# A change to a kernel

A Trainium2 kernel in Tile. Each change is traced through the code before it is run; then its result is given, and at the end why.

## The inputs

From the reference program:

~~~python
kernel_name = 'mk_gnn_resnorm_d1_gnn_r8_62d724'
~~~

The reference program's inputs, by name, type and shape:

~~~text
x: float32 [8192, 256]
src: int32 [131072]
dst: int32 [131072]
edge_attr_64: float32 [131072, 64]
L0_gnn_w_e: float32 [64, 256]
L0_gnn_b_e: float32 [256]
L0_gnn_w1: float32 [256, 256]
L0_gnn_b1: float32 [256]
L0_gnn_w2: float32 [256, 256]
L0_gnn_b2: float32 [256]
L0_gnn_bn1_g: float32 [256]
L0_gnn_bn1_b: float32 [256]
L0_gnn_in_w: float32 [768, 256]
L0_gnn_in_b: float32 [768]
L0_gnn_out_w: float32 [256, 256]
L0_gnn_out_b: float32 [256]
L0_gnn_bn2_g: float32 [256]
L0_gnn_bn2_b: float32 [256]
L0_gnn_m_w1: float32 [256, 512]
L0_gnn_m_b1: float32 [512]
L0_gnn_m_w2: float32 [512, 256]
L0_gnn_m_b2: float32 [256]
L0_gnn_bn3_g: float32 [256]
L0_gnn_bn3_b: float32 [256]
~~~

## The kernel

This version passes the check below.

~~~python
from contextlib import ExitStack
import concourse.bass as bass
import concourse.tile as tile
from concourse import mybir
from concourse.bass import ds
from concourse.masks import make_identity
from concourse._compat import with_exitstack
FP = mybir.dt.float32
I32 = mybir.dt.int32
AF = mybir.ActivationFunctionType
ALU = mybir.AluOpType
AX = mybir.AxisListType
PSUM = bass.MemoryType.PSUM
DRAM = bass.MemoryType.DRAM
PE = mybir.EngineType.PE
P = 128
N, C, E, ED, H, NPG = 8192, 256, 131072, 64, 4, 32
DH = C // H
KC = C // P
BE = 1024
NB = E // BE
NH = 4
WN = P // NH
TJ = BE // NH // P
TB = NH * TJ
NPB = N // NB
WB = 160
WL = 48
CH = 512
NCH = N // CH
BPC = NB // NCH
TN = CH // P
GT = P // NPG
NX = 20
ND = 2
NS = 10
XH = 256
AGG_ROWS = N + 2 * P
TE = 8
RS = 1.0 / (1.0 + 1e-5) ** 0.5
LN_EPS = 1e-5
LATER = -1.0
VECS = ["b1", "b2", "bn1_g", "bn1_b", "in_b", "out_b", "bn2_g", "bn2_b", "m_b1", "m_b2", "bn3_g", "bn3_b"]
@with_exitstack
def gnn_kernel(ctx: ExitStack, tc: tile.TileContext, x, src, dst, edge_attr, w, out):
    nc = tc.nc
    const = ctx.enter_context(tc.tile_pool(name="const", bufs=1))
    dram = ctx.enter_context(tc.tile_pool(name="dram", bufs=1, space=DRAM))
    srcd = const.tile([P, ND * NH, TJ], I32, name="srcd")
    for b in range(ND):
        (nc.sync, nc.scalar)[b].dma_start(
            srcd[:, b * NH : (b + 1) * NH, :], src[b * BE : (b + 1) * BE].rearrange("(g p j) -> p g j", p=P, j=TJ)
        )
    ident = const.tile([P, P], FP, name="ident")
    make_identity(nc, ident)
    iota_n = const.tile([P, WB], FP, name="iota_n")
    nc.gpsimd.iota(iota_n, pattern=[[1, WB]], base=0, channel_multiplier=0, allow_small_or_imprecise_dtypes=True)
    iota_p = const.tile([P, 1], FP, name="iota_p")
    nc.gpsimd.iota(iota_p, pattern=[[0, 1]], base=0, channel_multiplier=1, allow_small_or_imprecise_dtypes=True)
    eps_t = const.tile([P, 1], FP, name="eps_t")
    nc.vector.memset(eps_t, LN_EPS)
    sel = const.tile([P, P], FP, name="sel")
    nc.vector.memset(sel, 0.0)
    for h in range(2):
        nc.vector.memset(sel[h * ED : h * ED + 1, :], 1.0)
    xb = dram.tile([N, C], FP, name="xb")
    agg = dram.tile([AGG_ROWS, C], FP, name="agg")
    srci = const.tile([P, NB, TB], I32, name="srci")
    rel = const.tile([P, NB, TB], FP, name="rel")
    wrow = const.tile([P, NB], FP, name="wrow")
    width = const.tile([1, 1], I32, name="width")
    we = const.tile([P, C], FP, name="we")
    be = const.tile([P, C], FP, name="be")
    w1 = const.tile([P, KC, C], FP, name="w1")
    w2 = const.tile([P, KC, C], FP, name="w2")
    mw1 = const.tile([P, KC, 2 * C], FP, name="mw1")
    mw2 = const.tile([P, 2 * KC, C], FP, name="mw2")
    inT = const.tile([P, KC, 3 * C], FP, name="inT")
    outT = const.tile([P, KC, C], FP, name="outT")
    nrows = sum(w[v].shape[0] // P for v in VECS)
    vec = const.tile([P, nrows], FP, name="vec")
    col = {}
    r = 0
    for v in VECS:
        n = w[v].shape[0] // P
        col[v] = (r, n)
        r += n
    def v_(name, i=0, n=1):
        return vec[:, col[name][0] + i : col[name][0] + i + n]
    bd = const.tile([P, TN, H, GT, NPG], FP, name="bd")
    s1 = const.tile([P, KC], FP, name="s1")
    s2 = const.tile([P, KC], FP, name="s2")
    s3 = const.tile([P, KC], FP, name="s3")
    s12 = const.tile([P, KC], FP, name="s12")
    cA = const.tile([P, KC], FP, name="cA")
    c3 = const.tile([P, KC], FP, name="c3")
    fast = ExitStack()
    epool = fast.enter_context(tc.tile_pool(name="edge", bufs=1))
    npool = fast.enter_context(tc.tile_pool(name="node", bufs=1))
    pps = fast.enter_context(tc.tile_pool(name="fast_ps", bufs=1, space=PSUM))
    def bank():
        return pps.tile([P, CH], FP, name="at", tag="at", bufs=2)
    def bank2():
        return pps.tile([P, 2, CH], FP, name="pe", tag="pe", bufs=2)
    xs_of = {}
    def gather(b):
        xs = epool.tile([P, NH, TJ, C], FP, name="xs", tag="xs", bufs=4)
        for h in range(NH):
            for j in range(TJ):
                idx = srcd[:, b * NH + h, j : j + 1] if b < ND else srci[:, b, h * TJ + j : h * TJ + j + 1]
                nc.gpsimd.indirect_dma_start(
                    out=xs[:, h, j, :],
                    out_offset=None,
                    in_=x if b < NX else xb[:, :],
                    in_offset=bass.IndirectOffsetOnAxis(ap=idx, axis=0),
                )
        xs_of[b] = xs
    ea_of = {}
    def load_edges(b):
        if b % 2:
            return
        ea = epool.tile([P, 2, NH, TJ * ED], FP, name="ea", tag="ea", bufs=2)
        nc.sync.dma_start(
            ea.rearrange("p s h d -> p (s h) d"),
            edge_attr[b * BE : (b + 2) * BE, :].rearrange("(g p j) d -> p g (j d)", p=P, j=TJ),
        )
        for s in range(2):
            ea_of[b + s] = ea[:, s]
    gather(0)
    load_edges(0)
    gather(1)
    load_edges(2)
    eaT_of = {}
    def edge_transpose(b):
        ea = ea_of.pop(b)
        tp = pps.tile([P, NH, P], FP, name="tp", tag="sm", bufs=1)
        for h in range(NH):
            nc.tensor.transpose(tp[:, h, :], ea[:, h, :], ident)
        eaT = epool.tile([P, NH, P], FP, name="eaT", tag="eaT", bufs=2)
        nc.scalar.copy(eaT, tp)
        eaT_of[b] = eaT
    with tc.tile_pool(name="setup", bufs=1) as sp:
        srci_r = npool.tile([P, BE], I32, name="srci_r", tag="y")
        dsti_r = npool.tile([P, BE], I32, name="dsti_r", tag="h1")
        nc.sync.dma_start(srci_r, src.rearrange("(s e) -> s e", s=NB))
        nc.sync.dma_start(dsti_r, dst.rearrange("(s e) -> s e", s=NB))
        for h in range(2):
            nc.scalar.dma_start(we[h * ED : (h + 1) * ED, :], w["w_e"])
        nc.scalar.dma_start(be, w["b_e"][None, :].to_broadcast([P, C]))
        in_r = npool.tile([P, 3 * KC, C], FP, name="in_r", tag="m1")
        out_r = npool.tile([P, KC, C], FP, name="out_r", tag="vn")
        nc.scalar.dma_start(in_r, w["in_w"].rearrange("(o p) c -> p o c", p=P))
        vec_r = npool.tile([nrows, P], FP, name="vec_r", tag="pr")
        for v in VECS:
            r, n = col[v]
            nc.sync.dma_start(vec_r[r : r + n, :], w[v].rearrange("(r p) -> r p", p=P))
        nc.scalar.dma_start(out_r, w["out_w"].rearrange("(o p) c -> p o c", p=P))
        edge_transpose(0)
        edge_transpose(1)
        srcf = npool.tile([P, NH, P, TJ], FP, name="srcf", tag="zT")
        nc.vector.tensor_copy(srcf.rearrange("s h p j -> s (h p j)"), srci_r)
        for h in range(NH):
            ps = bank()[:, : TJ * NB].rearrange("p (j s) -> p j s", j=TJ)
            for j in range(TJ):
                nc.tensor.transpose(ps[:, j, :], srcf[:, h, :, j], ident)
            nc.vector.tensor_copy(srci[:, :, h * TJ : (h + 1) * TJ].rearrange("p s j -> p j s"), ps)
        nc.vector.memset(bd, 0.0)
        def turned(rows, cols, no):
            for o in range(no):
                ps = bank()[:, : KC * P].rearrange("p (k n) -> p k n", k=KC)
                for k in range(KC):
                    nc.tensor.transpose(ps[:, k, :], rows[:, o, k * P : (k + 1) * P], ident)
                nc.scalar.copy(cols[:, :, o * P : (o + 1) * P], ps)
        turned(in_r, inT, 3 * KC)
        ps = bank()[:, :nrows]
        nc.tensor.transpose(ps, vec_r, ident[:nrows, :nrows])
        nc.vector.tensor_copy(vec, ps)
        for s, g in ((s1, "bn1_g"), (s2, "bn2_g"), (s3, "bn3_g")):
            nc.vector.tensor_scalar(s, v_(g, 0, KC), RS, None, ALU.mult)
        nc.vector.tensor_add(s12, s1, s2)
        t1 = sp.tile([P, KC], FP, name="t1")
        t2 = sp.tile([P, KC], FP, name="t2")
        nc.vector.tensor_mul(t1, s1, v_("b2", 0, KC))
        nc.vector.tensor_mul(t2, s2, v_("out_b", 0, KC))
        nc.vector.tensor_add(t1, t1, v_("bn1_b", 0, KC))
        nc.vector.tensor_add(t2, t2, v_("bn2_b", 0, KC))
        nc.vector.tensor_add(cA, t1, t2)
        t3 = sp.tile([P, KC], FP, name="t3")
        nc.vector.tensor_mul(t3, s3, v_("m_b2", 0, KC))
        nc.vector.tensor_add(c3, t3, v_("bn3_b", 0, KC))
        turned(out_r, outT, KC)
        dstf = npool.tile([P, NH, P, TJ], FP, name="dstf", tag="oT")
        nc.vector.tensor_copy(dstf.rearrange("s h p j -> s (h p j)"), dsti_r)
        dst3 = dstf.rearrange("s h p j -> s h (p j)")
        lo = sp.tile([P, NH], FP, name="lo")
        hi = sp.tile([P, NH], FP, name="hi")
        nc.vector.tensor_reduce(lo, dst3, AX.X, ALU.min)
        nc.vector.tensor_reduce(hi, dst3, AX.X, ALU.max)
        nc.vector.tensor_sub(dst3, dst3, lo[:, :, None].to_broadcast([P, NH, BE // NH]))
        for h in range(NH):
            ps = bank()[:, : TJ * NB].rearrange("p (j s) -> p j s", j=TJ)
            for j in range(TJ):
                nc.tensor.transpose(ps[:, j, :], dstf[:, h, :, j], ident)
            nc.vector.tensor_copy(rel[:, :, h * TJ : (h + 1) * TJ].rearrange("p s j -> p j s"), ps)
        base = sp.tile([P, 1], FP, name="base")
        nc.vector.tensor_scalar(base, iota_p, float(NPB), float(-WL), ALU.mult, ALU.add)
        over = sp.tile([P, 3, NH], FP, name="over")
        nc.vector.tensor_sub(over[:, 0, :], hi, lo)
        nc.vector.tensor_scalar(over[:, 0, :], over[:, 0, :], float(WN - 1), None, ALU.subtract)
        nc.vector.tensor_scalar(lo, lo, base, None, ALU.subtract)
        nc.vector.tensor_scalar(over[:, 1, :], lo, -1.0, None, ALU.mult)
        nc.vector.tensor_scalar(over[:, 2, :], hi, base, float(WB - 1), ALU.subtract, ALU.subtract)
        worst = sp.tile([P, 1], FP, name="worst")
        nc.vector.tensor_reduce(worst, over.rearrange("p a h -> p (a h)"), AX.X, ALU.max)
        lo2 = npool.tile([P, NH, WN], FP, name="lo2", tag="qk")
        nc.vector.tensor_copy(lo2, lo[:, :, None].to_broadcast([P, NH, WN]))
        iota_w = sp.tile([P, 1], FP, name="iota_w")
        nc.vector.tensor_copy(iota_w, iota_p)
        for h in range(1, NH):
            step = sp.tile([P, 1], FP, name="step", tag="step", bufs=2)
            nc.vector.tensor_scalar(step, iota_p, float(h * WN), float(-WN), ALU.is_ge, ALU.mult)
            nc.vector.tensor_add(iota_w, iota_w, step)
        ps = bank()[:, : 2 * NB].rearrange("p (i s) -> p i s", i=2)
        nc.tensor.transpose(ps[:, 0, :], lo2.rearrange("p h n -> p (h n)"), ident)
        nc.tensor.transpose(ps[:, 1, :], worst.to_broadcast([P, P]), ident)
        nc.vector.tensor_scalar(wrow, ps[:, 0, :], iota_w, None, ALU.add)
        widthf = sp.tile([1, 1], FP, name="widthf")
        nc.vector.tensor_reduce(widthf, ps[0:1, 1, :], AX.X, ALU.max)
        nc.vector.tensor_scalar(widthf, widthf, 0.0, None, ALU.max)
        nc.vector.tensor_copy(width, widthf)
    def attention(n0, st, pool, bank, bank2):
        xn = st["xn"] = pool.tile([P, TN, C], FP, name="xn", tag="xn", bufs=4)
        nc.sync.dma_start(xn, x[ds(n0, CH), :].rearrange("(t p) c -> p t c", p=P))
        xT = st["xT"] = pool.tile([P, KC, CH], FP, name="xT", tag="xT", bufs=4)
        hA = st["hA"] = pool.tile([P, KC, CH], FP, name="hA", tag="hA", bufs=4)
        for k in range(KC):
            ps = bank()
            for t in range(TN):
                nc.tensor.transpose(ps[:, t * P : (t + 1) * P], xn[:, t, k * P : (k + 1) * P], ident)
            nc.scalar.copy(xT[:, k, :], ps)
            nc.scalar.activation(
                hA[:, k, :], xT[:, k, :], AF.Identity, scale=s12[:, k : k + 1], bias=cA[:, k : k + 1]
            )
        yield 0.9
        qk = pool.tile([P, 2 * KC, CH], FP, name="qk", tag="qk")
        for o in range(2 * KC):
            ps = bank()
            for k in range(KC):
                nc.tensor.matmul(
                    ps, inT[:, k, o * P : (o + 1) * P], xT[:, k, :], start=(k == 0), stop=(k == KC - 1)
                )
            nc.scalar.activation(qk[:, o, :], ps, AF.Identity, bias=v_("in_b", o))
            yield 1.7
        vn = pool.tile([P, TN, C], FP, name="vn", tag="vn")
        for t0 in range(0, TN, 2):
            ps = bank()
            for t in range(t0, t0 + 2):
                for k in range(KC):
                    nc.tensor.matmul(
                        ps[:, (t - t0) * C : (t - t0 + 1) * C],
                        xT[:, k, t * P : (t + 1) * P],
                        inT[:, k, 2 * C :],
                        start=(k == 0),
                        stop=(k == KC - 1),
                    )
            nc.vector.tensor_copy(vn[:, t0 : t0 + 2, :].rearrange("p t c -> p (t c)"), ps)
            st["v"] = t0 + 2 == TN
            yield 1.7
        pr = pool.tile([P, TN, H, NPG], FP, name="pr", tag="pr")
        for hh in range(H // 2):
            two = bank2()
            for t in range(TN):
                for s in range(2):
                    a = t * P
                    nc.tensor.matmul(
                        two[:, s, a : a + P],
                        qk[s * DH : (s + 1) * DH, hh, a : a + P],
                        qk[s * DH : (s + 1) * DH, KC + hh, a : a + P],
                        start=True,
                        stop=True,
                    )
            two4 = two.rearrange("p s (t k) -> p s t k", t=TN)
            for g in range(GT):
                q = slice(g * NPG, (g + 1) * NPG)
                nc.scalar.copy(pr[q, :, 2 * hh : 2 * hh + 2, :].rearrange("p t s k -> p s t k"), two4[q, :, :, q])
        yield 1.8
        prf = pr.rearrange("p t h k -> p (t h k)")
        pr3 = pr.rearrange("p t h k -> p (t h) k")
        mx = pool.tile([P, TN * H], FP, name="mx", tag="mx")
        nc.vector.tensor_reduce(mx, pr3, AX.X, ALU.max)
        nc.vector.tensor_sub(pr3, pr3, mx[:, :, None].to_broadcast([P, TN * H, NPG]))
        nc.scalar.activation(prf, prf, AF.Exp, scale=1.0 / DH**0.5)
        sm = pool.tile([P, TN * H], FP, name="sm", tag="sm")
        nc.vector.tensor_reduce(sm, pr3, AX.X, ALU.add)
        nc.vector.reciprocal(sm, sm)
        nc.vector.tensor_mul(pr3, pr3, sm[:, :, None].to_broadcast([P, TN * H, NPG]))
        for g in range(GT):
            q = slice(g * NPG, (g + 1) * NPG)
            nc.vector.transpose(bd[q, :, :, g, :].rearrange("p t h q -> p (t h) q"), pr3[q])
        yield LATER
        oT = pool.tile([P, KC, CH], FP, name="oT", tag="oT")
        for k in range(KC):
            ps = bank()
            for t in range(TN):
                for s in range(2):
                    h = 2 * k + s
                    nc.tensor.matmul(
                        ps[s * DH : (s + 1) * DH, t * P : (t + 1) * P],
                        vn[:, t, h * DH : (h + 1) * DH],
                        bd[:, t, h].rearrange("p g q -> p (g q)"),
                        start=True,
                        stop=True,
                    )
            nc.scalar.activation(oT[:, k, :], ps, AF.Identity, bias=v_("in_b", 2 * KC + k))
        yield 1.8
        for o in range(KC):
            ps = bank()
            for k in range(KC):
                nc.tensor.matmul(
                    ps, outT[:, k, o * P : (o + 1) * P], oT[:, k, :], start=(k == 0), stop=(k == KC - 1)
                )
            nc.vector.scalar_tensor_tensor(
                hA[:, o, :], ps, s2[:, o : o + 1], hA[:, o, :], op0=ALU.mult, op1=ALU.add
            )
            yield 1.7
        st["done"] = True
    def dense(n0, st, pool, bank, t_a=0, t_z=TN, own=("h1", "m1", "zT", "y", "")):
        assert st["done"]
        nt = t_z - t_a
        cs, ts, part = slice(t_a * P, t_z * P), slice(t_a, t_z), nt / TN
        xn, tT, hA = st["xn"][:, ts, :], st["xT"][:, :, cs], st["hA"][:, :, cs]
        def layer(wt, nk, o, act):
            ps = bank()[:, : nt * P]
            for k in range(nk):
                nc.tensor.matmul(
                    ps, wt[:, k, o * P : (o + 1) * P], act[:, k, :], start=(k == 0), stop=(k == nk - 1)
                )
            return ps
        h1 = pool.tile([P, KC, nt * P], FP, name="h1", tag=own[0])
        for o in range(KC):
            nc.scalar.activation(h1[:, o, :], layer(w1, KC, o, tT), AF.Relu, bias=v_("b1", o))
            yield 1.7 * part
        for o in range(KC):
            nc.vector.scalar_tensor_tensor(
                hA[:, o, :], layer(w2, KC, o, h1), s1[:, o : o + 1], hA[:, o, :], op0=ALU.mult, op1=ALU.add
            )
            yield 1.7 * part
        m1 = pool.tile([P, 2 * KC, nt * P], FP, name="m1", tag=own[1])
        for o in range(2 * KC):
            nc.scalar.activation(m1[:, o, :], layer(mw1, KC, o, hA), AF.Relu, bias=v_("m_b1", o))
            yield 1.7 * part
        zT = pool.tile([P, KC, nt * P], FP, name="zT", tag=own[2])
        for o in range(KC):
            nc.scalar.activation(
                zT[:, o, :], hA[:, o, :], AF.Identity, scale=s3[:, o : o + 1], bias=c3[:, o : o + 1]
            )
        for o in range(KC):
            nc.vector.scalar_tensor_tensor(
                zT[:, o, :], layer(mw2, 2 * KC, o, m1), s3[:, o : o + 1], zT[:, o, :], op0=ALU.mult, op1=ALU.add
            )
            yield 3.4 * part
        y = pool.tile([P, nt, C], FP, name="y", tag=own[3])
        st6 = pool.tile([P, TN, 6], FP, name="st", tag="st" + own[4])
        mv = pool.tile([P, TN, 2], FP, name="mv", tag="mv" + own[4])
        for t2 in range(0, nt, 2):
            n2 = min(2, nt - t2)
            ps = bank()[:, : n2 * C].rearrange("p (t c) -> p t c", t=n2)
            for t in range(n2):
                for k in range(KC):
                    nc.tensor.transpose(
                        ps[:, t, k * P : (k + 1) * P], zT[:, k, (t2 + t) * P : (t2 + t + 1) * P], ident
                    )
            nc.vector.tensor_add(y[:, t2 : t2 + n2, :], ps, xn[:, t2 : t2 + n2, :])
        for t in range(nt):
            nc.vector.bn_stats(st6[:, t, :], y[:, t, :])
            nc.vector.bn_aggr(mv[:, t, :], st6[:, t, :])
        rstd = pool.tile([P, TN], FP, name="rstd", tag="rstd" + own[4])
        nc.scalar.activation(rstd[:, :nt], mv[:, :nt, 1], AF.Sqrt, bias=eps_t)
        nc.vector.reciprocal(rstd[:, :nt], rstd[:, :nt])
        for t in range(nt):
            nc.vector.tensor_scalar(
                y[:, t, :], y[:, t, :], mv[:, t, 0:1], rstd[:, t : t + 1], ALU.subtract, ALU.mult
            )
        nc.sync.dma_start(out[ds(n0 + t_a * P, nt * P), :].rearrange("(t p) c -> p t c", p=P), y)
        yield 0.9 * part
    chunk = [{} for _ in range(NCH)]
    msg_of, oh_of = {}, {}
    def edge_products(b):
        eaT, xs = eaT_of.pop(b), xs_of.pop(b)
        msg = epool.tile([P, NH, TJ, C], FP, name="msg", tag="msg", bufs=3)
        for h in range(0, NH, 2):
            pe = bank2().rearrange("p i (u c) -> p i u c", u=2)
            for u in range(2):
                for i in range(2):
                    rows = slice(i * ED, (i + 1) * ED)
                    nc.tensor.matmul(
                        pe[:, i, u, :], eaT[rows, h + u, :], we[rows, :],
                        start=(b >= NX or u == 0), stop=(b >= NX), skip_group_check=True,
                    )
            if b < NX:
                for u in range(2):
                    for i in range(2):
                        rows = slice(i * ED, (i + 1) * ED)
                        nc.tensor.matmul(
                            pe[:, i, u, :], sel[rows, :], be[rows, :], start=False, stop=True, skip_group_check=True
                        )
            n = 2 if b < NB - 1 else 1
            for u in range(0, 2, n):
                hs = slice(h + u, h + u + n)
                nc.vector.tensor_add(
                    msg[:, hs].rearrange("p u i c -> p i u c"), pe[:, :, u : u + n, :],
                    xs[:, hs].rearrange("p u i c -> p i u c"),
                )
                nc.scalar.activation(msg[:, hs], msg[:, hs], AF.Relu)
        msg_of[b] = msg
    def edge_hot(b):
        oh = oh_of[b] = epool.tile([P, TB, WN], FP, name="oh", tag="oh", bufs=2)
        nc.vector.tensor_tensor(
            oh,
            iota_n[:, None, :WN].to_broadcast([P, TB, WN]),
            rel[:, b, :, None].to_broadcast([P, TB, WN]),
            ALU.is_equal,
        )
    def edge_sums(blocks):
        pw = pps.tile([P, 2, C], FP, name="pw", tag="sm", bufs=1)
        for i, b in enumerate(blocks):
            msg, oh = msg_of.pop(b), oh_of.pop(b)
            for j in range(TJ):
                for h in range(NH):
                    nc.tensor.matmul(
                        pw[h * WN : (h + 1) * WN, i, :], oh[:, h * TJ + j, :], msg[:, h, j, :],
                        start=(j == 0), stop=(j == TJ - 1), skip_group_check=True,
                    )
        n = len(blocks)
        ws = epool.tile([P, 2, C], FP, name="ws", tag="ws", bufs=2)
        nc.scalar.copy(ws[:, :n], pw[:, :n])
        oh2 = epool.tile([P, 2, WB], FP, name="oh2", tag="oh2")
        for i, b in enumerate(blocks):
            nc.vector.tensor_scalar(oh2[:, i, :], iota_n, wrow[:, b : b + 1], None, ALU.is_equal)
        return blocks, ws, oh2
    def edge_place(blocks, ws, oh2):
        l2 = pps.tile([P, KC, C], FP, name="l2", tag="l2", bufs=1)
        last = len(blocks) - 1
        for i in range(last + 1):
            for k in range(KC):
                nc.tensor.matmul(
                    l2[:, k, i * NPB : i * NPB + WB], ws[:, i, k * P : (k + 1) * P], oh2[:, i, :],
                    start=(i == 0 and k == 0), stop=(i == last), skip_group_check=True,
                )
        n = blocks[0] * NPB - WL
        end = n + last * NPB + WB
        for c in range(max(n, 0) // CH, (min(end, N) - 1) // CH + 1):
            assert chunk[c]["v"]
            a, z = max(n, c * CH), min(end, (c + 1) * CH)
            xT = chunk[c]["xT"][:, :, a - c * CH : z - c * CH]
            nc.vector.tensor_add(xT, l2[:, :, a - n : z - n], xT)
    xp_of = {}
    def copy_x(i):
        k = CH // XH
        for c in range(k * i - k, k * i):
            if 0 <= c < N // XH:
                xp = xp_of.pop(c)
                nc.vector.tensor_add(xp, xp, be[:, None, :].to_broadcast([P, XH // P, C]))
                nc.sync.dma_start(xb[c * XH : (c + 1) * XH, :].rearrange("(p t) c -> p t c", p=P), xp)
        for c in range(k * i, k * i + k):
            if c < N // XH:
                xp = xp_of[c] = epool.tile([P, XH // P, C], FP, name="xp", tag="xp", bufs=2)
                nc.sync.dma_start(xp, x[c * XH : (c + 1) * XH, :].rearrange("(p t) c -> p t c", p=P))
    class Work:
        def __init__(self):
            self.streams, self.rest, self.turn, self.owed = ([], []), [0, 0], 0, 0.0
        def add(self, stream, gen):
            self.streams[stream].append(gen)
        def piece(self, i):
            gens = self.streams[i]
            while gens:
                t = next(gens[0], None)
                if t is not None:
                    return t
                gens.pop(0)
            return None
        def run(self, us):
            self.owed += us
            for i in range(2):
                self.rest[i] = max(self.rest[i] - 1, 0)
            while self.owed > 0:
                ready = [i for i in (self.turn, 1 - self.turn) if self.streams[i] and not self.rest[i]]
                if not ready:
                    break
                t = self.piece(ready[0])
                if t == LATER:
                    self.rest[ready[0]] = 2
                elif t is not None:
                    self.owed -= t
                    self.turn = 1 - ready[0]
            self.owed = min(self.owed, 2.0)
        def finish(self):
            while any(self.streams):
                self.run(1e9)
    work = Work()
    PER = 39.0 / BPC
    OTHER = ("vn", "qk", "oT", "pr", "o")
    parts = [
        (NCH - 2, 0, 2, OTHER), (NCH - 2, 2, 4, None), (NCH - 1, 0, 2, OTHER), (NCH - 1, 2, 3, None),
        (NCH - 1, 3, 4, OTHER),
    ]
    with tc.manual_schedule(engines={PE}):
        attends = [attention(c * CH, chunk[c], npool, bank, bank2) for c in range(NCH)]
        for g in attends[:2]:
            next(g)
        for g in attends[:3]:
            work.add(0, g)
        waiting = []
        def place(sums):
            edge_place(*sums)
            done = sums[0][-1]
            while parts:
                c, t_a, t_z, own = parts[0]
                if done < min((c * CH + t_z * P - 1 + WL) // NPB, NB - 1):
                    break
                parts.pop(0)
                d = dense(c * CH, chunk[c], npool, bank, t_a, t_z, *([own] if own else []))
                work.add(0 if own else 1, d)
        b = 0
        while b < NB:
            n = 2 if b < NB - NS else 1
            blocks = range(b, b + n)
            per = PER if n == 2 else 1.3 * PER
            for i in blocks:
                if i % 2 == 0 and i + 4 < NB:
                    load_edges(i + 4)
                if i + 2 < NB:
                    gather(i + 2)
                c, at = divmod(i, BPC)
                if at == 4 and 1 <= c < NCH - 1:
                    work.add(1, dense((c - 1) * CH, chunk[c - 1], npool, bank))
                if at == 6 and c != 1 and max(c + 2, 3) < NCH:
                    work.add(0, attends[max(c + 2, 3)])
            copy_x(b)
            if 4 <= b < 8:
                for i in blocks:
                    wt, name = ((w1, "w1"), (w2, "w2"), (mw1, "m_w1"), (mw2, "m_w2"))[i - 4]
                    nc.sync.dma_start(wt, w[name].rearrange("(k p) m -> p k m", p=P))
            edge_products(b)
            sums = edge_sums(waiting) if waiting else None
            waiting = list(blocks)
            if n == 2:
                edge_products(b + 1)
            work.run(n * per / 2)
            if n == 2:
                copy_x(b + 1)
            for i in blocks:
                edge_hot(i)
            for i in blocks:
                if i + 2 < NB:
                    edge_transpose(i + 2)
                if sums:
                    place(sums)
                    sums = None
            if b < NB - 1:
                work.run(n * per / 2)
            b += n
        work.run(2.0)
        sums = edge_sums(waiting)
        work.run(1.0)
        place(sums)
        work.finish()
    fast.close()
    wide = nc.values_load(width[0:1, 0:1])
    with tc.If(wide > 0):
        with tc.tile_pool(name="gen", bufs=1) as pool, tc.tile_pool(name="gen_ps", bufs=1, space=PSUM) as ps_pool:
            iota_g = pool.tile([P, P], FP, name="iota_g")
            nc.vector.tensor_copy(iota_g, iota_n[:, :P])
            before = pool.tile([P, P], FP, name="before")
            nc.vector.tensor_scalar(before, iota_g, iota_p, None, ALU.is_lt)
            spare = pool.tile([P, 1], FP, name="spare")
            nc.vector.tensor_scalar(spare, iota_p, float(AGG_ROWS - P), None, ALU.add)
            zeros = pool.tile([P, C], FP, name="zeros")
            nc.vector.memset(zeros, 0.0)
            nc.sync.dma_start(
                agg.rearrange("(p r) c -> p r c", p=P), zeros[:, None, :].to_broadcast([P, AGG_ROWS // P, C])
            )
            with tc.For_i(0, E, P * TE) as e0:
                ea = pool.tile([P, TE, ED], FP, name="gea")
                nc.sync.dma_start(ea, edge_attr[ds(e0, P * TE), :].rearrange("(p j) d -> p j d", j=TE))
                si = pool.tile([P, TE], I32, name="gsi")
                nc.sync.dma_start(si, src[ds(e0, P * TE)].rearrange("(p j) -> p j", j=TE))
                di = pool.tile([P, TE], I32, name="gdi")
                nc.sync.dma_start(di, dst[ds(e0, P * TE)].rearrange("(p j) -> p j", j=TE))
                df = pool.tile([P, TE], FP, name="gdf")
                nc.vector.tensor_copy(df, di)
                xs = pool.tile([P, TE, C], FP, name="gxs")
                for j in range(TE):
                    nc.gpsimd.indirect_dma_start(
                        out=xs[:, j, :],
                        out_offset=None,
                        in_=xb[:, :],
                        in_offset=bass.IndirectOffsetOnAxis(ap=si[:, j : j + 1], axis=0),
                    )
                for j in range(TE):
                    tp = ps_pool.tile([ED, P], FP, name="gtp", bufs=1)
                    nc.tensor.transpose(tp, ea[:, j, :], ident)
                    et = pool.tile([ED, P], FP, name="get", bufs=2)
                    nc.scalar.copy(et, tp)
                    pe = ps_pool.tile([P, C], FP, name="gpe", bufs=2)
                    nc.tensor.matmul(pe, et, we[:ED, :], start=True, stop=True)
                    msg = pool.tile([P, C], FP, name="gmsg", bufs=2)
                    nc.vector.tensor_add(msg, pe, xs[:, j, :])
                    nc.scalar.activation(msg, msg, AF.Relu)
                    d = df[:, j : j + 1]
                    pt = ps_pool.tile([P, P], FP, name="gpt", bufs=1)
                    nc.tensor.transpose(pt, d.to_broadcast([P, P]), ident)
                    same = pool.tile([P, P], FP, name="gsame", bufs=2)
                    nc.vector.tensor_scalar(same, pt, d, None, ALU.is_equal)
                    pw = ps_pool.tile([P, C], FP, name="gpw", bufs=2)
                    nc.tensor.matmul(pw, same, msg, start=True, stop=True)
                    ws = pool.tile([P, C], FP, name="gws", bufs=2)
                    nc.vector.tensor_copy(ws, pw)
                    dup = pool.tile([P, 4], FP, name="gdup", bufs=2)
                    scr = pool.tile([P, P], FP, name="gscr", bufs=2)
                    nc.vector.scalar_tensor_tensor(
                        scr, same, 1.0, before, op0=ALU.mult, op1=ALU.mult, accum_out=dup[:, 0:1]
                    )
                    nc.vector.tensor_scalar(dup[:, 1:2], dup[:, 0:1], 0.0, None, ALU.is_gt)
                    nc.vector.tensor_sub(dup[:, 2:3], spare, d)
                    nc.vector.tensor_mul(dup[:, 3:4], dup[:, 1:2], dup[:, 2:3])
                    wi = pool.tile([P, 1], I32, name="gwi", bufs=2)
                    nc.vector.tensor_add(wi, dup[:, 3:4], d)
                    nc.gpsimd.indirect_dma_start(
                        out=agg[:, :],
                        out_offset=bass.IndirectOffsetOnAxis(ap=wi[:, :1], axis=0),
                        in_=ws,
                        in_offset=None,
                        compute_op=ALU.add,
                    )
        with tc.tile_pool(name="gfin", bufs=1) as pool, tc.tile_pool(name="gfin_ps", bufs=1, space=PSUM) as ps_pool:
            def gbank():
                return ps_pool.tile([P, CH], FP, name="gat", tag="gat", bufs=4)
            def gbank2():
                return ps_pool.tile([P, 2, CH], FP, name="gat2", tag="gat2", bufs=2)
            with tc.For_i(0, N, CH) as n0:
                st = {}
                for _ in attention(n0, st, pool, gbank, gbank2):
                    pass
                tn = pool.tile([P, TN, C], FP, name="tn")
                nc.sync.dma_start(tn, agg[ds(n0, CH), :].rearrange("(t p) c -> p t c", p=P))
                for k in range(KC):
                    ps = gbank()
                    for t in range(TN):
                        nc.tensor.transpose(ps[:, t * P : (t + 1) * P], tn[:, t, k * P : (k + 1) * P], ident)
                    nc.vector.tensor_add(st["xT"][:, k, :], ps, st["xT"][:, k, :])
                for _ in dense(n0, st, pool, gbank):
                    pass
_WEIGHTS = ["w_e", "b_e", "w1", "b1", "w2", "b2", "bn1_g", "bn1_b", "in_w", "in_b", "out_w", "out_b",
            "bn2_g", "bn2_b", "m_w1", "m_b1", "m_w2", "m_b2", "bn3_g", "bn3_b"]
_INS = ["x", "src", "dst", "edge_attr_64"] + [f"L0_gnn_{n}" for n in _WEIGHTS]
def kernel(**inputs):
    import numpy as _np
    import concourse.bacc as _bacc
    from concourse.bass_utils import run_bass_kernel_spmd as _run
    nc = _bacc.Bacc("TRN2", target_bir_lowering=False, num_devices=1)
    arrays, args = {}, {}
    for name in _INS:
        a = _np.ascontiguousarray(inputs[name])
        arrays[f"in_{name}_dram"] = a
        args[name] = nc.dram_tensor(
            f"in_{name}_dram", a.shape, mybir.dt.from_np(a.dtype), kind="ExternalInput"
        ).ap()
    out = nc.dram_tensor("out_0_dram", (N, C), FP, kind="ExternalOutput").ap()
    with tile.TileContext(nc) as tc:
        gnn_kernel(
            tc, args["x"], args["src"], args["dst"], args["edge_attr_64"],
            {n: args[f"L0_gnn_{n}"] for n in _WEIGHTS}, out,
        )
    r = _run(nc, [arrays], core_ids=[0])
    return r.results[0]["out_0_dram"]
~~~

## The check

Each version is built for the chip and then run in the instruction-level simulator with its race detector on. The run must end, and the outputs must be finite and agree with the reference within bounds. A version can fail by a data race, a semaphore race, a deadlock, NaN or inf, wrong values, a read of memory that it has not written, or a refusal by the build. The simulator fills memory that was never written with NaN and refuses most reads of bytes that still belong to an earlier tile. Tile gives a tile its slot at its first write; tiles of one tag take their slots in the order in which the code first writes them, while other ready work may be reordered; a deadlock over slots is found when the kernel is built.

## Change 1, to the kernel above

~~~diff
--- before.py
+++ after.py
@@ -31,15 +31,14 @@
 BPC = NB // NCH
 TN = CH // P
 GT = P // NPG
-NX = 20
+NX = 18
 ND = 2
-NS = 10
-XH = 256
+NS = 8
 AGG_ROWS = N + 2 * P
 TE = 8
 RS = 1.0 / (1.0 + 1e-5) ** 0.5
 LN_EPS = 1e-5
-LATER = -1.0
+REST, BEHIND = -1.0, -2.0
 VECS = ["b1", "b2", "bn1_g", "bn1_b", "in_b", "out_b", "bn2_g", "bn2_b", "m_b1", "m_b2", "bn3_g", "bn3_b"]
 @with_exitstack
 def gnn_kernel(ctx: ExitStack, tc: tile.TileContext, x, src, dst, edge_attr, w, out):
@@ -99,7 +98,7 @@
     npool = fast.enter_context(tc.tile_pool(name="node", bufs=1))
     pps = fast.enter_context(tc.tile_pool(name="fast_ps", bufs=1, space=PSUM))
     def bank():
-        return pps.tile([P, CH], FP, name="at", tag="at", bufs=2)
+        return pps.tile([P, CH], FP, name="at", tag="at", bufs=3)
     def bank2():
         return pps.tile([P, 2, CH], FP, name="pe", tag="pe", bufs=2)
     xs_of = {}
@@ -228,9 +227,10 @@
         nc.vector.tensor_reduce(widthf, ps[0:1, 1, :], AX.X, ALU.max)
         nc.vector.tensor_scalar(widthf, widthf, 0.0, None, ALU.max)
         nc.vector.tensor_copy(width, widthf)
-    def attention(n0, st, pool, bank, bank2):
+    def attention_front(n0, st, pool, bank):
         xn = st["xn"] = pool.tile([P, TN, C], FP, name="xn", tag="xn", bufs=4)
         nc.sync.dma_start(xn, x[ds(n0, CH), :].rearrange("(t p) c -> p t c", p=P))
+        yield REST
         xT = st["xT"] = pool.tile([P, KC, CH], FP, name="xT", tag="xT", bufs=4)
         hA = st["hA"] = pool.tile([P, KC, CH], FP, name="hA", tag="hA", bufs=4)
         for k in range(KC):
@@ -242,7 +242,7 @@
                 hA[:, k, :], xT[:, k, :], AF.Identity, scale=s12[:, k : k + 1], bias=cA[:, k : k + 1]
             )
         yield 0.9
-        qk = pool.tile([P, 2 * KC, CH], FP, name="qk", tag="qk")
+        qk = st["qk"] = pool.tile([P, 2 * KC, CH], FP, name="qk", tag="qk")
         for o in range(2 * KC):
             ps = bank()
             for k in range(KC):
@@ -250,7 +250,10 @@
                     ps, inT[:, k, o * P : (o + 1) * P], xT[:, k, :], start=(k == 0), stop=(k == KC - 1)
                 )
             nc.scalar.activation(qk[:, o, :], ps, AF.Identity, bias=v_("in_b", o))
+            st["front"] = o == 2 * KC - 1
             yield 1.7
+    def attention_back(st, pool, bank, bank2):
+        xT, hA, qk = st["xT"], st["hA"], st["qk"]
         vn = pool.tile([P, TN, C], FP, name="vn", tag="vn")
         for t0 in range(0, TN, 2):
             ps = bank()
@@ -266,6 +269,7 @@
             nc.vector.tensor_copy(vn[:, t0 : t0 + 2, :].rearrange("p t c -> p (t c)"), ps)
             st["v"] = t0 + 2 == TN
             yield 1.7
+        yield BEHIND
         pr = pool.tile([P, TN, H, NPG], FP, name="pr", tag="pr")
         for hh in range(H // 2):
             two = bank2()
@@ -283,6 +287,7 @@
             for g in range(GT):
                 q = slice(g * NPG, (g + 1) * NPG)
                 nc.scalar.copy(pr[q, :, 2 * hh : 2 * hh + 2, :].rearrange("p t s k -> p s t k"), two4[q, :, :, q])
+        st["scores"] = True
         yield 1.8
         prf = pr.rearrange("p t h k -> p (t h k)")
         pr3 = pr.rearrange("p t h k -> p (t h) k")
@@ -290,6 +295,7 @@
         nc.vector.tensor_reduce(mx, pr3, AX.X, ALU.max)
         nc.vector.tensor_sub(pr3, pr3, mx[:, :, None].to_broadcast([P, TN * H, NPG]))
         nc.scalar.activation(prf, prf, AF.Exp, scale=1.0 / DH**0.5)
+        yield 0.0
         sm = pool.tile([P, TN * H], FP, name="sm", tag="sm")
         nc.vector.tensor_reduce(sm, pr3, AX.X, ALU.add)
         nc.vector.reciprocal(sm, sm)
@@ -297,7 +303,7 @@
         for g in range(GT):
             q = slice(g * NPG, (g + 1) * NPG)
             nc.vector.transpose(bd[q, :, :, g, :].rearrange("p t h q -> p (t h) q"), pr3[q])
-        yield LATER
+        yield REST
         oT = pool.tile([P, KC, CH], FP, name="oT", tag="oT")
         for k in range(KC):
             ps = bank()
@@ -322,8 +328,8 @@
             nc.vector.scalar_tensor_tensor(
                 hA[:, o, :], ps, s2[:, o : o + 1], hA[:, o, :], op0=ALU.mult, op1=ALU.add
             )
+            st["done"] = o == KC - 1
             yield 1.7
-        st["done"] = True
     def dense(n0, st, pool, bank, t_a=0, t_z=TN, own=("h1", "m1", "zT", "y", "")):
         assert st["done"]
         nt = t_z - t_a
@@ -376,18 +382,19 @@
             nc.vector.bn_aggr(mv[:, t, :], st6[:, t, :])
         rstd = pool.tile([P, TN], FP, name="rstd", tag="rstd" + own[4])
         nc.scalar.activation(rstd[:, :nt], mv[:, :nt, 1], AF.Sqrt, bias=eps_t)
+        st["dense"] = t_z == TN
+        yield 0.9 * part
         nc.vector.reciprocal(rstd[:, :nt], rstd[:, :nt])
         for t in range(nt):
             nc.vector.tensor_scalar(
                 y[:, t, :], y[:, t, :], mv[:, t, 0:1], rstd[:, t : t + 1], ALU.subtract, ALU.mult
             )
         nc.sync.dma_start(out[ds(n0 + t_a * P, nt * P), :].rearrange("(t p) c -> p t c", p=P), y)
-        yield 0.9 * part
+        yield 0.0
     chunk = [{} for _ in range(NCH)]
-    msg_of, oh_of = {}, {}
+    pe_of, msg_of, oh_of = {}, {}, {}
     def edge_products(b):
-        eaT, xs = eaT_of.pop(b), xs_of.pop(b)
-        msg = epool.tile([P, NH, TJ, C], FP, name="msg", tag="msg", bufs=3)
+        eaT = eaT_of.pop(b)
         for h in range(0, NH, 2):
             pe = bank2().rearrange("p i (u c) -> p i u c", u=2)
             for u in range(2):
@@ -404,7 +411,13 @@
                         nc.tensor.matmul(
                             pe[:, i, u, :], sel[rows, :], be[rows, :], start=False, stop=True, skip_group_check=True
                         )
-            n = 2 if b < NB - 1 else 1
+            pe_of[b, h] = pe
+    def edge_messages(b):
+        xs = xs_of.pop(b)
+        msg = msg_of[b] = epool.tile([P, NH, TJ, C], FP, name="msg", tag="msg", bufs=3)
+        n = 2 if b < NB - 1 else 1
+        for h in range(0, NH, 2):
+            pe = pe_of.pop((b, h))
             for u in range(0, 2, n):
                 hs = slice(h + u, h + u + n)
                 nc.vector.tensor_add(
@@ -412,7 +425,6 @@
                     xs[:, hs].rearrange("p u i c -> p i u c"),
                 )
                 nc.scalar.activation(msg[:, hs], msg[:, hs], AF.Relu)
-        msg_of[b] = msg
     def edge_hot(b):
         oh = oh_of[b] = epool.tile([P, TB, WN], FP, name="oh", tag="oh", bufs=2)
         nc.vector.tensor_tensor(
@@ -439,7 +451,7 @@
             nc.vector.tensor_scalar(oh2[:, i, :], iota_n, wrow[:, b : b + 1], None, ALU.is_equal)
         return blocks, ws, oh2
     def edge_place(blocks, ws, oh2):
-        l2 = pps.tile([P, KC, C], FP, name="l2", tag="l2", bufs=1)
+        l2 = pps.tile([P, KC, C], FP, name="l2", tag="sm", bufs=1)
         last = len(blocks) - 1
         for i in range(last + 1):
             for k in range(KC):
@@ -455,115 +467,133 @@
             xT = chunk[c]["xT"][:, :, a - c * CH : z - c * CH]
             nc.vector.tensor_add(xT, l2[:, :, a - n : z - n], xT)
     xp_of = {}
-    def copy_x(i):
-        k = CH // XH
-        for c in range(k * i - k, k * i):
-            if 0 <= c < N // XH:
-                xp = xp_of.pop(c)
-                nc.vector.tensor_add(xp, xp, be[:, None, :].to_broadcast([P, XH // P, C]))
-                nc.sync.dma_start(xb[c * XH : (c + 1) * XH, :].rearrange("(p t) c -> p t c", p=P), xp)
-        for c in range(k * i, k * i + k):
-            if c < N // XH:
-                xp = xp_of[c] = epool.tile([P, XH // P, C], FP, name="xp", tag="xp", bufs=2)
-                nc.sync.dma_start(xp, x[c * XH : (c + 1) * XH, :].rearrange("(p t) c -> p t c", p=P))
+    steps = [[("m1", 0, 2), ("y", 2, 1)], [("h1", 3, 1), ("zT", 4, 1)], [("m1", 5, 2), ("y", 7, 1)],
+             [("h1", 8, 1), ("zT", 9, 1)], [("m1", 10, 2), ("y", 12, 1)], [("h1", 13, 1), ("zT", 14, 1)],
+             [("y", 15, 1)]]
+    def rows(ap, c, n):
+        return ap[c * CH : (c + n) * CH, :].rearrange("(p t) c -> p t c", p=P)
+    def copy_load(i):
+        for tag, c, n in steps[i] if i < len(steps) else []:
+            xp = xp_of[c] = npool.tile([P, n * TN, C], FP, name="xp", tag=tag)
+            nc.sync.dma_start(xp, rows(x, c, n))
+    def copy_store(i):
+        for _, c, n in steps[i] if 0 <= i < len(steps) else []:
+            xp = xp_of.pop(c)
+            nc.vector.tensor_add(xp, xp, be[:, None, :].to_broadcast([P, n * TN, C]))
+            nc.sync.dma_start(rows(xb, c, n), xp)
     class Work:
-        def __init__(self):
-            self.streams, self.rest, self.turn, self.owed = ([], []), [0, 0], 0, 0.0
-        def add(self, stream, gen):
-            self.streams[stream].append(gen)
-        def piece(self, i):
-            gens = self.streams[i]
-            while gens:
-                t = next(gens[0], None)
-                if t is not None:
-                    return t
-                gens.pop(0)
-            return None
-        def run(self, us):
+        def __init__(self, n):
+            self.streams = [[] for _ in range(n)]
+            self.rest, self.behind, self.turn, self.owed = [0] * n, [False] * n, 0, 0.0
+        def add(self, stream, ready, gen):
+            self.streams[stream].append((ready, gen))
+        def may(self, i, behind):
+            s = self.streams[i]
+            return s and not self.rest[i] and (behind or not self.behind[i]) and s[0][0]()
+        def run(self, us, behind=False):
             self.owed += us
-            for i in range(2):
-                self.rest[i] = max(self.rest[i] - 1, 0)
+            n = len(self.streams)
+            self.rest = [max(r - 1, 0) for r in self.rest]
             while self.owed > 0:
-                ready = [i for i in (self.turn, 1 - self.turn) if self.streams[i] and not self.rest[i]]
-                if not ready:
+                i = next((i % n for i in range(self.turn, self.turn + n) if self.may(i % n, behind)), None)
+                if i is None:
                     break
-                t = self.piece(ready[0])
-                if t == LATER:
-                    self.rest[ready[0]] = 2
-                elif t is not None:
+                if behind:
+                    self.behind[i] = False
+                t = next(self.streams[i][0][1], None)
+                if t is None:
+                    self.streams[i].pop(0)
+                elif t == REST:
+                    self.rest[i] = 2
+                elif t == BEHIND:
+                    self.behind[i] = True
+                else:
                     self.owed -= t
-                    self.turn = 1 - ready[0]
+                    self.turn = (i + 1) % n
             self.owed = min(self.owed, 2.0)
         def finish(self):
             while any(self.streams):
-                self.run(1e9)
-    work = Work()
-    PER = 39.0 / BPC
+                self.run(1e9, True)
+    BACK, FRONT, DENSE, DENSE2 = range(4)
+    work = Work(4)
+    PER = 5.6
     OTHER = ("vn", "qk", "oT", "pr", "o")
-    parts = [
-        (NCH - 2, 0, 2, OTHER), (NCH - 2, 2, 4, None), (NCH - 1, 0, 2, OTHER), (NCH - 1, 2, 3, None),
-        (NCH - 1, 3, 4, OTHER),
-    ]
-    with tc.manual_schedule(engines={PE}):
-        attends = [attention(c * CH, chunk[c], npool, bank, bank2) for c in range(NCH)]
-        for g in attends[:2]:
-            next(g)
-        for g in attends[:3]:
-            work.add(0, g)
-        waiting = []
-        def place(sums):
-            edge_place(*sums)
-            done = sums[0][-1]
-            while parts:
-                c, t_a, t_z, own = parts[0]
-                if done < min((c * CH + t_z * P - 1 + WL) // NPB, NB - 1):
-                    break
-                parts.pop(0)
-                d = dense(c * CH, chunk[c], npool, bank, t_a, t_z, *([own] if own else []))
-                work.add(0 if own else 1, d)
+    placed = -1
+    with tc.manual_schedule(engines={PE, mybir.EngineType.DVE, mybir.EngineType.Activation}):
+        def summed(c, t_z=TN):
+            last = min((c * CH + t_z * P - 1 + WL) // NPB, NB - 1)
+            return lambda: placed >= last and chunk[c].get("done") and (t_z == TN or chunk[NCH - 1].get("done"))
+        for c in range(NCH):
+            st, before, same = chunk[c], chunk[c - 1], chunk[c - 4]
+            front = attention_front(c * CH, st, npool, bank)
+            if c < 2:
+                next(front)
+                next(front)
+            work.add(
+                FRONT,
+                lambda c=c, b=before, s=same: (c < 1 or b.get("scores")) and (c < 4 or s.get("dense")),
+                front,
+            )
+            work.add(BACK, lambda s=st: s.get("front"), attention_back(st, npool, bank, bank2))
+            if c < NCH - 2:
+                work.add(DENSE, summed(c), dense(c * CH, st, npool, bank))
+        for i, c, t_a, t_z in (
+            (DENSE2, NCH - 2, 0, 2), (DENSE, NCH - 2, 2, 4), (DENSE2, NCH - 1, 0, 2), (DENSE, NCH - 1, 2, 3),
+            (DENSE2, NCH - 1, 3, 4),
+        ):
+            d = dense(c * CH, chunk[c], npool, bank, t_a, t_z, *([OTHER] if i == DENSE2 else []))
+            ready = summed(c, t_z)
+            if i == DENSE2:
+                ready = lambda r=ready: r() and chunk[NCH - 1].get("done")
+            work.add(i, ready, d)
+        sums, waiting = None, []
         b = 0
         while b < NB:
             n = 2 if b < NB - NS else 1
             blocks = range(b, b + n)
-            per = PER if n == 2 else 1.3 * PER
             for i in blocks:
                 if i % 2 == 0 and i + 4 < NB:
                     load_edges(i + 4)
                 if i + 2 < NB:
                     gather(i + 2)
-                c, at = divmod(i, BPC)
-                if at == 4 and 1 <= c < NCH - 1:
-                    work.add(1, dense((c - 1) * CH, chunk[c - 1], npool, bank))
-                if at == 6 and c != 1 and max(c + 2, 3) < NCH:
-                    work.add(0, attends[max(c + 2, 3)])
-            copy_x(b)
-            if 4 <= b < 8:
-                for i in blocks:
+                if 4 <= i < 8:
                     wt, name = ((w1, "w1"), (w2, "w2"), (mw1, "m_w1"), (mw2, "m_w2"))[i - 4]
                     nc.sync.dma_start(wt, w[name].rearrange("(k p) m -> p k m", p=P))
             edge_products(b)
-            sums = edge_sums(waiting) if waiting else None
+            edge_messages(b)
+            if waiting:
+                sums = edge_sums(waiting)
             waiting = list(blocks)
             if n == 2:
                 edge_products(b + 1)
-            work.run(n * per / 2)
+            if b == NB - 1:
+                work.run(2.0)
+                edge_place(*sums)
+                placed = sums[0][-1]
+                break
+            work.run(0.45 * n * PER)
             if n == 2:
-                copy_x(b + 1)
+                edge_messages(b + 1)
+                copy_store(b // 2 - 1)
+                copy_load(b // 2)
+            for k, i in enumerate(blocks):
+                if i + 2 < NB:
+                    edge_transpose(i + 2)
+                    work.run(0.15 * n * PER, True)
+                if sums and k == 0:
+                    edge_place(*sums)
+                    placed, sums = sums[0][-1], None
+                    work.run(0.15 * n * PER, True)
             for i in blocks:
                 edge_hot(i)
-            for i in blocks:
-                if i + 2 < NB:
-                    edge_transpose(i + 2)
-                if sums:
-                    place(sums)
-                    sums = None
-            if b < NB - 1:
-                work.run(n * per / 2)
+            work.run((0.25 if n == 2 else 0.4) * n * PER, True)
             b += n
-        work.run(2.0)
+        edge_hot(NB - 1)
+        work.run(4.0, True)
         sums = edge_sums(waiting)
-        work.run(1.0)
-        place(sums)
+        work.run(1.0, True)
+        edge_place(*sums)
+        placed = NB - 1
         work.finish()
     fast.close()
     wide = nc.values_load(width[0:1, 0:1])
@@ -640,7 +670,9 @@
                 return ps_pool.tile([P, 2, CH], FP, name="gat2", tag="gat2", bufs=2)
             with tc.For_i(0, N, CH) as n0:
                 st = {}
-                for _ in attention(n0, st, pool, gbank, gbank2):
+                for _ in attention_front(n0, st, pool, gbank):
+                    pass
+                for _ in attention_back(st, pool, gbank, gbank2):
                     pass
                 tn = pool.tile([P, TN, C], FP, name="tn")
                 nc.sync.dma_start(tn, agg[ds(n0, CH), :].rearrange("(t p) c -> p t c", p=P))
~~~

### Trace

1. The diff, in order.
- Constants: `NX` 20 to 18, `NS` 10 to 8, `XH` gone, `LATER` becomes `REST` and `BEHIND`.
- `bank()` tag "at" goes from 2 to 3 PSUM slots, and `l2` moves from its own tag to "sm".
- `attention` splits into `attention_front` and `attention_back`, with flags `front`, `v`, `scores`, `done`.
- `dense` sets `st["dense"]` and yields before the reciprocal.
- `edge_products` splits off `edge_messages`, with `pe` tiles held in `pe_of`.
- The x copy leaves epool tag "xp" (2 slots) for npool tags "m1", "y", "h1", "zT", following `steps`.
- `Work` gets four streams with readiness gates. `manual_schedule` now fixes PE, DVE and Activation.
- The block loop is rewritten, and the generic path calls the two attention halves.

2. PSUM. "at" takes 3 banks, "pe" takes 2 slots of 2 banks, and "sm" takes 1, so 8 banks in all. The Trainium skill's PSUM page gives 8 banks of 2 KiB per partition. `l2` is 2*256*4 = 2048 bytes, one bank. Its widest write is i=1, columns 64 to 224 of 256. This fits.

3. Tag "sm" holds `tp`, `pw` and `l2` in turn. `pw` ends at `nc.scalar.copy(ws[:, :n], pw[:, :n])`, inside `edge_sums`. `tp` ends at its `nc.scalar.copy(eaT, tp)`, and `l2` at the adds in `edge_place`. Each tenant's last access is written before the next tenant's first write, so this closes.

4. Tag "pe": can the scores take `bank2()` while `edge_products(b + 1)` holds both slots? The run between products and messages is `work.run(0.45 * n * PER)`, with `behind` False. `yield BEHIND` stops the BACK stream through `(behind or not self.behind[i])`. Runs with True come only after `edge_messages(b + 1)`. This closes.

5. The assert `chunk[c]["v"]`. Blocks 0 and 1 are placed at b=2. Iteration 0 gives 5.04+1.68+1.68+2.8 = 11.2, and iteration 2 gives 6.72 before the placement. Chunk 0 needs 4*1.7 for qk and 2*1.7 for vn, 10.2 in all, with front 1 gated on `scores`. The assert holds. Chunk 1 is needed first for blocks 6 and 7 (end = 6*64-48+224 = 560), placed at b=8, far later. This closes.

6. Tags xn, xT and hA have 4 slots. Front c waits for `s.get("dense")` of chunk c-4. By that flag xT, hA and xn have had their last reads; only y, mv and rstd remain. This closes.

7. "qk" has one slot. Front c+1 waits for `scores` of c, which is set after the last read of qk. DENSE2 reuses vn, qk, oT and pr only after chunk 15 is `done`. This closes.

8. The x copy in npool. The iteration with n == 2 does `copy_store(b // 2 - 1)` and then `copy_load(b // 2)`. By hand:
- b=0 loads step 0 (m1, y).
- b=2 stores step 0 and loads step 1 (h1, zT).
- b=8 stores step 3 and loads step 4 (m1, y).
- b=10 stores step 4 and loads step 5, `[("h1", 13, 1), ("zT", 14, 1)]`.
- b=12 stores step 5 and loads step 6 (y).
- b=14 stores step 6.

The data is complete before gather(18), which is issued at i=16 and is the first to read `xb`. Step coverage is 0-1, 2, 3, 4, 5-6, 7, 8, 9, 10-11, 12, 13, 14, 15: all 16 chunks once. A step 0 tile is [P, 8, 256], the size of m1, and the others match their tags.

9. Can `dense(0)` take these tags while a copy holds them? Each tag has one slot, since npool has bufs=1 and no override is given. The gate is `placed >= last`, with last = (0+512-1+48)//64 = 559//64 = 8. In iteration b=10, `waiting` holds blocks 8 and 9, so `edge_place` sets `placed` to 9. Chunk 0 has long been `done`. The gate therefore opens in iteration 10, after `copy_load(5)` has put xp(13) in "h1" and xp(14) in "zT". Nothing in `summed` looks at the copy.

10. What runs before `copy_store(5)`? After the placement at b=10 come runs of 1.68, 1.68 and 2.8. At b=12 comes 5.04 ahead of `copy_store(5)`, giving about 11.2 in total. FRONT cannot start chunk 4 before `dense(0)` sets its flag. About 69 of budget has passed, and the front and back of chunks 0 to 3 cost about 70.6, so BACK is likely the main competitor. Round robin through `self.turn = (i + 1) % n` gives DENSE a turn at least every third paid piece. DENSE thus emits `nc.scalar.activation(h1[:, o, :], ...)`, and with about half of 11.2 it reaches both h1 pieces (3.4) and the first w2 piece.

11. Who frees "h1"? xp(13) is last read by the `tensor_add` and the store DMA of `copy_store(5)` at b=12, written after these dense pieces. The h1 write on Activation waits for that release. DVE is also held to code order by `manual_schedule`, so the `tensor_add(xp, ...)` cannot move ahead of earlier DVE work.

12. Does that earlier DVE work depend on the blocked Activation stream?
- If h1 is written in the first run after the placement, `nc.scalar.copy(eaT, tp)` for block 13 comes behind it. Then `edge_products(13)` on PE cannot run, and the `tensor_add` of `edge_messages(13)`, before `copy_store(5)`, waits.
- If it falls later, the w2 piece does `scalar_tensor_tensor(hA, layer(w2, KC, o, h1), ...)` on DVE, which needs h1.
- `edge_sums(waiting)` at b=12 also needs Activation to drain `pw`.
- The matmuls of `layer(w2, KC, o, h1)` read h1, so they stall PE, before `edge_products(13)` if they come early enough.

Either main path closes a cycle: the h1 write waits for the xp(13) release, that for DVE, and DVE for h1 or for later Activation work.

13. Could the scheduler escape by reordering? The three engines in the cycle are exactly those in `engines={PE, mybir.EngineType.DVE, mybir.EngineType.Activation}`. Before, only PE was fixed, and xp had its own tag in epool. Nor can h1 take the slot before xp(13): the first write of xp(13) comes earlier in the code, and tiles of one tag are first written in that order.

14. Remaining places. `edge_hot(NB - 1)` covers the block skipped by `break`, and b=127 places block 126 before it. The generic path uses each generator to the end, ignoring yields. `nc.sync` x loads and weight loads are plain HWDGE copies. No fault here.

15. Weighing: the assert, PSUM and the pe slots all close. The single-slot "h1" shared by xp(13) and the first `dense` does not: the dense gate opens at b=10 while the copy is emptied at b=12, on engines held to code order. The exact interleaving of pieces was estimated, but either main path meets the cycle. The forecast is a slot deadlock found when the kernel is built.

Verdict before the run: it deadlocks (chance of passing: 7 in 100).

### Result

The version deadlocked.

~~~text
DeadlockException: Deadlock detected!
Tile xn_2045 (needed by I-2046, InstDMACopy from kernel.py::232) is waiting for a slot of tag 'xn' (without tag= or offset=, a tile's tag is its name) of pool 'node' (bufs=4); all of that tag's slots are held by xn_1216, xn_329, xn_347, xn_929.
Tile xs_1865 (needed by I-1868, InstDMACopy from kernel.py::110) is waiting for a slot of tag 'xs' (without tag= or offset=, a tile's tag is its name) of pool 'edge' (bufs=4); all of that tag's slots are held by xs_1443, xs_1468, xs_1665, xs_1690.
Tile h1_1627 (needed by I-1631, InstActivation from kernel.py::347) is waiting for a slot of tag 'h1' (without tag= or offset=, a tile's tag is its name) of pool 'node' (bufs=1); all of that tag's slots are held by xp_1582.
Tile ea_1863 (needed by I-1864, InstDMACopy from kernel.py::122) is waiting for a slot of tag 'ea' (without tag= or offset=, a tile's tag is its name) of pool 'edge' (bufs=2); all of that tag's slots are held by ea_1441, ea_1663.
If the tiles on a line above must be live at the same time, raise bufs= for their tag or give some of them another tag.
  line 702, in kernel: with tile.TileContext(nc) as tc:
~~~

## Trying a fix

Steps 9 to 12 found this fault: `h1_1627`, first written by I-1631, needs the only "h1" slot, held by `xp_1582`. The gate in `summed` has to wait until the copy has emptied its shared tags; adding `not xp_of` covers "h1", "m1", "zT" and "y" together.

~~~diff
--- before.py
+++ after.py
@@ -523,5 +523,7 @@
         def summed(c, t_z=TN):
             last = min((c * CH + t_z * P - 1 + WL) // NPB, NB - 1)
-            return lambda: placed >= last and chunk[c].get("done") and (t_z == TN or chunk[NCH - 1].get("done"))
+            return lambda: (
+                not xp_of and placed >= last and chunk[c].get("done") and (t_z == TN or chunk[NCH - 1].get("done"))
+            )
         for c in range(NCH):
             st, before, same = chunk[c], chunk[c - 1], chunk[c - 4]
~~~

`copy_store(6)` empties `xp_of` at b=14, so `dense(0)` first writes its tags after every copy's last use. The new risk is the assert on `v`: chunk 4 waits for `dense(0)` and is first placed at b=32. About 100 of budget lies between, against roughly 20.4 for `dense(0)` and 11.1 for chunk 4 up to `v`, shared with other streams. That leaves room; a second fault hidden by the deadlock remains possible. Chance of passing: 86 in 100.

The patched version passed the check.

The pass confirms that `not xp_of` cures the fault: `dense(0)` first writes the shared tags after their copies end. Against "About 100 of budget", the nominal sum to the b=32 assert is 7.84 + 8*12.88 + 6.72 = 117.6, which widens the margin. The shared tags and engine order stay; an earlier `dense(0)` is given up. A separate copy tag is another place and was not tried. The patched version was not run on a chip.

## Why change 1 failed

A one-slot tag passes on only after its holder's last reader, and a wait for it cannot be resolved if that reader stands behind the waiter, here through fixed engine order and the waits between engines. The message shows the wait for the slot, and the `manual_schedule` line shows the fixed order. Before the change `xp` had its own two-slot tag in `epool`, so no compute tile waited for a slot that the copy held, and only PE was held to code order.

On a chip. The build stops while the instructions are being ordered, so no program exists and nothing reaches a chip.

The trace in hindsight. Steps 9 to 13 decided it. The message confirms holder and waiter, and its numbering puts the dense write in iteration 10.

Recounted: 69.44 of budget before the placement against 70.6 of attention work, and 1.68 + 1.68 + 2.8 + 5.04 = 11.2 afterwards.

Step 10's share for DENSE was an estimate; the result settles that a dense piece was emitted in iteration 10. Step 12's first case named block 13's add as stopped; the held `xs` slots show an add of block 12 stopped already. A w2 piece emitted in iteration 10, whose matmul on PE and `scalar_tensor_tensor` on DVE both need h1, can account for that. Which instruction stopped PE or DVE first remains open. The patched version's pass bears out the gate as the place to mend.

To carry over. When staging tiles share a tag's slots with compute tiles and engine order is fixed, check that the compute tile's first write is emitted after the code that empties the staging tile, or that this code does not depend on anything behind that write.
